# A change to a kernel

A Trainium2 kernel in raw Bass. Each change is traced through the code before it is run; then its result is given, and at the end why.

## The inputs

From the reference program:

~~~python
kernel_name = 'mk_xattn_seq_d4_seqx_r4_b56f73'
~~~

The reference program's inputs, by name, type and shape:

~~~text
x: float32 [4, 512, 512]
ctx_2048: float32 [4, 1601, 512]
mask_BxS2_bf1: bool [4, 1601]
mask_Bx1xSxS2_ff0: float32 [4, 1, 512, 1601]
mask_BxS2_ik0: int32 [4, 1601]
L0_xattn_ln1_w: float32 [512]
L0_xattn_ln1_b: float32 [512]
L0_xattn_ln2_w: float32 [512]
L0_xattn_ln2_b: float32 [512]
L0_xattn_maa_x: float32 [512]
L0_xattn_maa_w1: float32 [512, 160]
L0_xattn_maa_w2: float32 [5, 32, 512]
L0_xattn_maa_stack: float32 [5, 512]
L0_xattn_time_decay: float32 [512]
L0_xattn_decay_w1: float32 [512, 64]
L0_xattn_decay_w2: float32 [64, 512]
L0_xattn_faaaa: float32 [32, 16]
L0_xattn_Wr: float32 [512, 512]
L0_xattn_Wk: float32 [512, 512]
L0_xattn_Wv: float32 [512, 512]
L0_xattn_Wg: float32 [512, 512]
L0_xattn_Wo: float32 [512, 512]
L0_xattn_gn_w: float32 [512]
L0_xattn_gn_b: float32 [512]
L0_xattn_ffn_maa_k: float32 [512]
L0_xattn_ffn_maa_r: float32 [512]
L0_xattn_ffn_Wk: float32 [512, 512]
L0_xattn_ffn_Wr: float32 [512, 512]
L0_xattn_ffn_Wv: float32 [512, 512]
L1_xattn_Wq: float32 [512, 512]
L1_xattn_Wk: float32 [512, 512]
L1_xattn_Wv: float32 [512, 512]
L1_xattn_Wo: float32 [512, 512]
L1_xattn_ln_gamma: float32 [512]
L1_xattn_ln_beta: float32 [512]
L1_xattn_gate: float32 [1]
L2_xattn_Wq: float32 [512, 512]
L2_xattn_bq: float32 [512]
L2_xattn_Wk: float32 [512, 128]
L2_xattn_bk: float32 [128]
L2_xattn_Wv: float32 [512, 128]
L2_xattn_bv: float32 [128]
L2_xattn_Wo: float32 [512, 512]
L2_xattn_bo: float32 [512]
L2_xattn_gamma: float32 [512]
L2_xattn_beta: float32 [512]
L3_xattn_q_w: float32 [512, 512]
L3_xattn_q_b: float32 [512]
L3_xattn_kv_w: float32 [512, 1024]
L3_xattn_kv_b: float32 [1024]
L3_xattn_out_w: float32 [512, 512]
L3_xattn_out_b: float32 [512]
L3_xattn_postnorm_w: float32 [512]
L3_xattn_mlp_w1: float32 [512, 2048]
L3_xattn_mlp_b1: float32 [2048]
L3_xattn_mlp_w2: float32 [2048, 512]
L3_xattn_mlp_b2: float32 [512]
~~~

## The kernel

This version passes the check below. Parts that the changes do not touch are left out, as marked.

~~~python
from contextlib import ExitStack
import concourse.bass as bass
from concourse import mybir
F32, F16 = mybir.dt.float32, mybir.dt.float16
U8, I32 = mybir.dt.uint8, mybir.dt.int32
ALU, ACT, AX = mybir.AluOpType, mybir.ActivationFunctionType, mybir.AxisListType
P = 128
B, T, E = 4, 512, 512
C = E // P
S2 = 1601
KT = 512
FULL, TAIL = S2 // KT, S2 % KT
# ... lines 13 to 15 left out
class Phase:
    def __init__(self, nc, ctx, tag):
        self.nc, self.ctx, self.tag, self.sems = nc, ctx, tag, []
    def sb(self, name, shape, dt=F32):
        return self.ctx.enter_context(self.nc.sbuf_tensor(f"{self.tag}_{name}", shape, dt))
    def ps(self, name, shape, dt=F32):
        return self.ctx.enter_context(self.nc.psum_tensor(f"{self.tag}_{name}", shape, dt))
    def sem(self, name):
        s = self.ctx.enter_context(self.nc.semaphore(f"{self.tag}_{name}"))
        self.sems.append(s)
        return s
# ... lines 27 to 36 left out
        self.eng, self.sem, self.n = eng, sem, 0
# ... lines 38 to 43 left out
        self.nc, self.pe, self.psum, self.product, self.drained, self.j = nc, pe, psum, product, drained, 0
# ... lines 45 to 55 left out
        self.nc, self.act, self.psum, self.product, self.drained, self.j = nc, act, psum, product, drained, 0
# ... lines 57 to 62 left out
def load_weights(sp, sem, pairs):
    for dst, src in pairs:
        sp.dma_start(dst, src).then_inc(sem, 16)
    sp.wait_ge(sem, 16 * len(pairs))
def chunked(w):
    return w.rearrange("(c p) n -> p c n", p=P)
def column(v):
    return v
def setup(nc, ctx, w):
    ph = Phase(nc, ctx, "const")
# ... lines 73 to 81 left out
    with ExitStack() as short:
# ... lines 83 to 86 left out
        row1 = rows.sb("row1", [B, S2], F16)
        row3 = rows.sb("row3", [B, S2], F16)
        block = short.enter_context(nc.Block())
        @block.sync
        def _(sp):
            sp.dma_start(m8[:], w["mask1"]).then_inc(loaded, 16)
            sp.dma_start(m32[:], w["mask3"]).then_inc(loaded, 16)
            sp.dma_start(k["ident"][:], w["c_ident"]).then_inc(loaded, 16)
            sp.dma_start(k["head"][:], w["c_head"]).then_inc(loaded, 16)
            sp.wait_ge(made, 1)
            for name, row in (("km1", row1), ("km3", row3)):
                for g in range(w[name].shape[1]):
                    sp.dma_start(w[name][:, g, :], row[:]).then_inc(stored, 16)
            sp.wait_ge(stored, 16 * 2 * QUAD)
        @block.vector
        def _(dve):
            link = Chain(dve, step)
            link(nc.vector.memset(k["mean"][:], 1.0 / E))
            link(nc.vector.memset(k["ones"][:], 1.0))
            link(nc.vector.memset(k["eps5"][:], 1e-5))
            link(nc.vector.memset(k["eps6"][:], 1e-6))
            dve.wait_ge(loaded, 16 * 4)
            link(nc.vector.tensor_scalar(k["headmean"][:], k["head"][:], 1.0 / HS, None, ALU.mult))
            for m, row in ((m8, row1), (m32, row3)):
                link(nc.vector.tensor_copy(keep[:], m[:]))
                link(nc.vector.tensor_scalar(keep[:], keep[:], 0.0, MASKED, ALU.not_equal, ALU.mult))
                link(nc.vector.tensor_scalar(row[:], keep[:], MASKED, None, ALU.subtract))
            nc.vector.memset(m8[:], 0).then_inc(made, 1)
    ph.renew()
    return k
# ... lines 117 to 123 stand in the diff
        dw1 = ph.sb("dw1", [P, C, 64])
        dw2 = ph.sb("dw2", [64, E])
        lnw, lnb, mx, td = (ph.sb(n, [P, C]) for n in ("lnw", "lnb", "mx", "td"))
        stack = ph.sb("stack", [P, 5, C])
        prev = ph.sb("prev", [P, B, C])
# ... lines 129 to 138 stand in the diff
        psum = ph.ps("psum", [P, 8, T])
        small, product, drained, step = ph.sem("small"), ph.sem("product"), ph.sem("drained"), ph.sem("step")
        vrounded, vsplit, vstored = ph.sem("vrounded"), ph.sem("vsplit"), ph.sem("vstored")
        wloaded = {n: ph.sem(f"{n}_loaded") for n in ("w1", "w2", "dw", "Wk", "Wv", "Wr", "Wg")}
# ... lines 143 to 149 stand in the diff
        def order():
            yield 0, "mean", range(1)
            yield 0, "std", range(1)
            yield 0, "lora", range(2)
            yield 0, "mix10", range(2 * C)
            yield 0, "mix23", range(2 * C)
            for b in range(B):
                more = b + 1 < B
                yield b, "decay1", range(1)
                yield b, "key", range(C)
# ... lines 160 to 162 left out
                yield b, "value", range(C)
                if more:
                    yield b + 1, "std", range(1)
                yield b, "mix4", range(C)
                yield b, "recept", range(C)
                if more:
                    yield b + 1, "lora", range(2)
                yield b, "gate", range(0, 2)
                if more:
                    yield b + 1, "mix10", range(2 * C)
                yield b, "gate", range(2, C)
                if more:
                    yield b + 1, "mix23", range(2 * C)
            yield B - 1, "masks", range(1)
        ends, total = {}, 0
        for b, what, part in order():
            total += len(part)
            ends[b, what] = total
        def out_index(b, what):
            return 5 * b + list(OUTS).index(what)
        with nc.Block() as block:
            @block.sync
            def _(sp):
# ... lines 186 to 193 left out
                def load_weight(sem, dst, src):
                    sp.dma_start(dst, src).then_inc(wloaded[sem], 16)
                load_x(0)
                for dst, src in ((lnw, "ln1_w"), (lnb, "ln1_b"), (mx, "maa_x"), (td, "time_decay"), (stack, "maa_stack")):
                    sp.dma_start(dst[:], w[src]).then_inc(small, 16)
                sp.dma_start(prev[:], w["prev1"].rearrange("b p c -> p b c")).then_inc(small, 16)
                load_weight("w1", w1[:], chunked(w["maa_w1"]))
                load_weight("w2", w2[:], w["maa_w2"][0:P, :])
# ... lines 202 to 211 stand in the diff
                for b in range(B):
                    for what in OUTS:
# ... lines 214 to 218 left out
                        for _ in range({"value": 1, "recept": 1, "gate": 2}.get(what, 0)):
# ... lines 220 to 222 left out
                        if what == "recept" and b + 2 < B:
                            load_x(b + 2)
                        if what == "recept":
                            sp.wait_ge(vsplit, b + 1)
                            for name, part in (("s_vhi", vhi), ("s_vlo", vlo)):
                                sp.dma_start(w[name][b].rearrange("c p t -> p c t"), part[:]).then_inc(vstored, 16)
# ... lines 229 to 232 left out
                sp.wait_ge(vstored, 32 * B)
                sp.wait_ge(flagged, 16)
            @block.tensor
            def _(pe):
# ... lines 237 to 247 left out
                for b, what, part in order():
# ... lines 249 to 254 left out
                    elif what == "lora":
                        if b == 0:
                            pe.wait_ge(wloaded["w1"], 16)
# ... lines 258 to 260 left out
                    elif what == "mix10":
                        if b == 0:
                            pe.wait_ge(wloaded["w2"], 32)
                        pe.wait_ge(drained, ends[b, "lora"])
                        mix_two(1, 0)
                    elif what == "mix23":
                        mix_two(2, 3)
                    elif what == "mix4":
                        for c in part:
                            group([(w2g[:, c * P:(c + 1) * P], thg[:])])
# ... lines 271 to 277 stand in the diff
                        for o in part:
                            group([(dw2[:, o * P:(o + 1) * P], dh_[:])])
                    elif what == "masks":
                        pe.wait_ge(marked, 1)
                        group([(k["ones"][:], odd[:])], n=2 * PLANES)
# ... lines 283 to 295 stand in the diff
                        if b:
                            act.wait_ge(centred, b)
                        drain(mean[:], ACT.Identity)
# ... lines 299 to 301 left out
                        if b:
                            act.wait_ge(shifted, b)
                        drain(rstd[:], ACT.Sqrt, bias=k["eps5"][:])
# ... lines 305 to 322 stand in the diff
                        drain(dh_[:], ACT.Tanh, m=64)
                    elif what == "masks":
                        drain(count[:], ACT.Identity, n=2 * PLANES)
                    else:
# ... lines 327 to 332 stand in the diff
                        if what == "decay2":
                            for o in part:
                                drain(dst[:, o, :], ACT.Exp, bias=td[:, o:o + 1])
                            act.wait_ge(drained, ends[b, "decay2"])
# ... lines 337 to 351 stand in the diff
                    link(nc.vector.tensor_tensor(sq[:, 0:2, :], of[:, 0:2, :], of[:, 2:C, :], ALU.add))
                    nc.vector.tensor_tensor(sq[:, 0, :], sq[:, 0, :], sq[:, 1, :], ALU.add).then_inc(totalled, 1)
                def interpolate(b, i):
                    link(nc.vector.tensor_tensor(lerp[i][:], lerp[i][:], dx[b % 2][:], ALU.mult))
                    nc.vector.tensor_tensor(lerp[i][:], lerp[i][:], xn[b % 2][:, :, 1:], ALU.add).then_inc(mixed, 1)
                for b, what, part in order():
                    xb, xnb, dxb = x[b % 2], xn[b % 2], dx[b % 2]
                    if what == "mean":
# ... lines 360 to 362 left out
                        nc.vector.tensor_tensor(xb[:], xb[:], bc(mean[:], C), ALU.subtract).then_inc(centred, 1)
                    elif what == "std":
                        dve.wait_ge(drained, ends[b, "std"])
# ... lines 366 to 371 stand in the diff
                        for c in range(C):
                            link(nc.vector.tensor_scalar(xnb[:, c, 1:], xb[:, c, :], lnw[:, c:c + 1], lnb[:, c:c + 1],
                                                         ALU.mult, ALU.add))
                        link(nc.vector.tensor_tensor(dxb[:], xnb[:, :, 0:T], xnb[:, :, 1:], ALU.subtract))
                        if b:
                            dve.wait_ge(product, ends[b - 1, "lora"])
                        for c in range(C):
                            ins = nc.vector.scalar_tensor_tensor(u[:, c, :], dxb[:, c, :], mx[:, c:c + 1], xnb[:, c, 1:],
                                                                 ALU.mult, ALU.add)
# ... lines 381 to 393 stand in the diff
                            dve.wait_ge(ploaded[j % 2], 16 * (j // 2 + 1))
                            nc.vector.reduce_max(extremes[:, 2 * j:2 * j + 1], plane[j % 2][:], AX.X).then_inc(reduced, 1)
                            nc.vector.tensor_reduce(extremes[:, 2 * j + 1:2 * j + 2], plane[j % 2][:], AX.X, ALU.min).then_inc(reduced, 1)
# ... lines 397 to 400 left out
                    if (b, what) == (B - 1, "mix4"):
# ... lines 402 to 412 left out
def norm_products(k, pe, group, x, squares, squared, n=T):
# ... lines 414 to 416 left out
def norm_drains(nc, act, drain, mean, centred_x, squares, std, eps, centred, squared, n=T):
# ... lines 418 to 421 left out
def norm_steps(nc, dve, link, x, mean, centred_x, std, gamma, beta, out, drained, centred, mean_at, std_at, done, n=T):
    dve.wait_ge(drained, mean_at)
    nc.vector.tensor_tensor(centred_x[:, :, 0:n], x[:, :, 0:n], bc(mean[:, 0:n], C), ALU.subtract).then_inc(centred, 1)
# ... lines 425 to 427 left out
    link(nc.vector.tensor_tensor(centred_x[:, :, 0:n], centred_x[:, :, 0:n], bc(std[:, 0:n], C), ALU.mult))
    for c in range(C):
        nc.vector.tensor_scalar(out[:, c, 0:n], centred_x[:, c, 0:n], gamma[:, c:c + 1], beta[:, c:c + 1],
                                ALU.mult, ALU.add).then_inc(done, 1)
def split_store(sp, sem, w, name, b, rows, hi, lo, cols=slice(0, T)):
    n = cols.stop - cols.start if isinstance(cols, slice) else T
    for part, half in (("hi", hi), ("lo", lo)):
        dst = w[name + part].rearrange("(b c p) t -> b p c t", b=B, p=P)[b]
        sp.dma_start(dst[:, :, cols], half[:, :, 0:n]).then_inc(sem, 16)
def rwkv_outputs(nc, w, k):
    with ExitStack() as ctx:
        ph = Phase(nc, ctx, "ffn")
        W = {n: ph.sb(n, [P, C, E]) for n in ("Wo0", "ffn_Wk", "ffn_Wr", "ffn_Wv", "Wq1")}
# ... lines 441 to 443 left out
        gate, g, sq, o, dx, mk, mr, kk, rr, oq = (big(n) for n in ("gate", "g", "sq", "o", "dx", "mk", "mr", "kk", "rr", "oq"))
        xn, prev = ph.sb("xn", [P, C, T + 1]), ph.sb("prev", [P, B, C])
        mean, std, gstd = ph.sb("mean", [P, T]), ph.sb("std", [P, T]), ph.sb("gstd", [P, T])
        qhi, qlo = big("qhi", F16), big("qlo", F16)
        headcol, headrow = ph.sb("headcol", [P, 32]), ph.sb("headrow", [P, P])
        psum = ph.ps("psum", [P, 8, T])
        small, rows, product, drained, step = (ph.sem(n) for n in ("small", "rows", "product", "drained", "step"))
        wloaded = {n: ph.sem(f"{n}_loaded") for n in W}
        aloaded, xloaded, xstored = ([ph.sem(f"{n}{i}") for i in range(2)] for n in ("aloaded", "xloaded", "xstored"))
        gloaded, cleared, built = ph.sem("gloaded"), ph.sem("cleared"), ph.sem("built")
        gcentred, gsquared, inverted, gated, residual, totalled, centred, squared, mixed, relu2, done, rounded, halved, qstored = (
            ph.sem(n) for n in ("gcentred", "gsquared", "inverted", "gated", "residual", "totalled", "centred", "squared", "mixed",
                                "relu2", "done", "rounded", "halved", "qstored"))
        HEADS8 = P // HS
        def order():
# ... lines 459 to 465 left out
            for b in range(B):
                more = b + 1 < B
                yield b, "key", range(C)
                if more:
                    yield b + 1, "gstd", range(1)
                yield b, "gate", range(C)
                if more:
                    yield b + 1, "gspread", range(C)
                yield b, "value", range(C)
# ... lines 475 to 485 left out
        ends, count = {}, 0
        for b, what, part in order():
            count += len(part)
            ends[b, what] = count
        with nc.Block() as block:
            @block.sync
            def _(sp):
# ... lines 493 to 496 left out
                def load_gate(b):
                    if b:
                        sp.wait_ge(gated, b)
                    sp.dma_start(gate[:], w["s_g"][b].rearrange("c p t -> p c t")).then_inc(gloaded, 16)
# ... lines 501 to 505 left out
                def load_weight(n):
                    sp.dma_start(W[n][:], chunked(w[n])).then_inc(wloaded[n], 16)
# ... lines 508 to 515 left out
                load_weight("Wo0")
                load_x(0)
                load_att(1)
                for n in ("ffn_Wk", "ffn_Wr", "ffn_Wv", "Wq1"):
                    load_weight(n)
# ... lines 521 to 536 left out
            def _(pe):
                group = Banks(nc, pe, psum, product, drained)
                def project(b, weight, src, part):
                    if b == 0:
                        pe.wait_ge(wloaded[weight], 16)
# ... lines 542 to 562 left out
                for b, what, part in order():
# ... lines 564 to 580 left out
                    elif what == "key":
                        pe.wait_ge(mixed, C * (2 * b + 1))
                        project(b, "ffn_Wk", mk, part)
                    elif what == "gate":
                        pe.wait_ge(mixed, C * (2 * b + 2))
# ... lines 586 to 593 left out
            def _(act):
# ... lines 595 to 600 left out
                for b, what, part in order():
# ... lines 602 to 616 left out
                    elif what == "out":
                        if b:
                            act.wait_ge(mixed, 2 * C * b)
                        for c in part:
                            drain(o[:, c, :], ACT.Identity)
                    elif what == "mean":
                        if b:
                            act.wait_ge(mixed, 2 * C * b)
# ... lines 625 to 629 left out
                    elif what == "key":
                        if b:
                            act.wait_ge(product, ends[b - 1, "value"])
# ... lines 633 to 646 left out
                    else:
                        act.wait_ge(done, b + 1)
                        for c in part:
                            drain(oq[:, c, :], ACT.Identity, scale=32 ** -0.5)
# ... lines 651 to 656 left out
            def _(dve):
# ... lines 658 to 666 left out
                for b, what, part in order():
# ... lines 668 to 671 left out
                    if what == "gmean":
                        nc.vector.tensor_tensor(a[:], a[:], g[:], ALU.subtract).then_inc(gcentred, 1)
# ... lines 674 to 676 left out
                    elif what == "gspread":
# ... lines 678 to 683 left out
                        nc.vector.tensor_tensor(a[:], a[:], gate[:], ALU.mult).then_inc(gated, 1)
# ... lines 685 to 689 left out
                    elif what == "mean":
                        nc.vector.tensor_tensor(o[:], xb[:], bc(mean[:], C), ALU.subtract).then_inc(centred, 1)
                        dve.wait_ge(squared, b + 1)
                        total_chunks(sq)
                    elif what == "std":
                        dve.wait_ge(squared, b + 1)
                        if b:
                            dve.wait_ge(mixed, 2 * C * b)
# ... lines 698 to 704 left out
                        if b:
                            dve.wait_ge(product, ends[b - 1, "gate"])
                        for m, dst in (("ffn_maa_k", mk), ("ffn_maa_r", mr)):
                            for c in range(C):
                                nc.vector.scalar_tensor_tensor(dst[:, c, :], dx[:, c, :], vec[m][:, c:c + 1],
                                                               xn[:, c, 1:], ALU.mult, ALU.add).then_inc(mixed, 1)
                    elif what == "key":
                        nc.vector.tensor_tensor(kk[:], kk[:], kk[:], ALU.mult).then_inc(relu2, 1)
# ... lines 713 to 715 left out
                    else:
# ... lines 717 to 719 left out
                        nc.vector.tensor_tensor(qlo[:], oq[:], qhi[:], ALU.subtract).then_inc(halved, 1)
        ph.renew()
WSCALE = 32.0
class Halves:
    def __init__(self, hi, lo):
        self.hi, self.lo = hi, lo
    def __getitem__(self, at):
        return Halves(self.hi[at], self.lo[at])
def split_pairs(pairs):
    return [p for l, r in pairs for p in ((l.hi, r.hi), (l.hi, r.lo), (l.lo, r.hi))]
# ... lines 730 to 761 left out
    if what in ("mean", "std"):
# ... lines 763 to 766 left out
def scan_and_keys(nc, w, k):
    with ExitStack() as ctx:
        ph = Phase(nc, ctx, "scan")
# ... lines 770 to 774 left out
        ends, when, cost, count = {}, {}, {}, 0
        for t, what, m in group_order(tiles):
# ... lines 777 to 781 left out
        for t, what, m in group_order(tiles):
# ... lines 783 to 786 left out
        def end(t, what, m=None):
# ... lines 788 to 796 left out
        S = [ph.sb(f"states{i}", [P, T + 1]) for i in range(SR)]
# ... lines 798 to 800 left out
        W = {n: Halves(ph.sb(n + "h", [P, C, m], F16), ph.sb(n + "l", [P, C, m], F16))
# ... lines 802 to 806 left out
        hi, lo = ([ph.sb(f"{n}{i}", [P, C, KT], F16) for i in range(2)] for n in ("hi", "lo"))
# ... lines 808 to 825 left out
        product, drained, copied = ph.sem("product"), ph.sem("drained"), ph.sem("copied")
        staged, whigh, wlow = [ph.sem(f"staged{i}") for i in range(6)], ph.sem("whigh"), ph.sem("wlow")
# ... lines 828 to 832 left out
        vstored = [ph.sem(f"valstored{i}") for i in range(4)]
# ... lines 834 to 841 left out
        with nc.Block() as block:
            @block.sync
            def _(sp):
# ... lines 845 to 857 left out
                def stage(j):
                    if j == 5:
                        sp.wait_ge(wlow, 3)
                    sp.dma_start(stages[j][1], chunked(w[stages[j][0]])).then_inc(staged[j], 16)
                def load_x(t):
                    if t.t == 1:
                        sp.wait_ge(wlow, 5)
# ... lines 865 to 867 left out
                def keys_out(t, nth, name, hi_, lo_):
                    sp.wait_ge(halves, 3 * t.t + nth)
                    for part, half in (("hi", hi_), ("lo", lo_)):
                        dst = rows_of(w[name + part], t.b)
                        sp.dma_start(dst[:, :, t.t0:t.t0 + t.n], half[:, :, 0:t.n]).then_inc(kstored[name], 16)
                def value_out(t, name, m, buf, sem):
                    sp.wait_ge(drained, end(t.t, name, m))
                    d = HS if name == "v2" else P
                    dst = w[name].rearrange("(b g) s d -> b s g d", b=B)[t.b, t.t0 + m * P:t.t0 + m * P + t.width[m]]
                    sp.dma_start(dst, buf[m][0:t.width[m]].rearrange("p (g d) -> p g d", d=d)).then_inc(sem, 16)
# ... lines 878 to 925 left out
                for half in stored:
                    sp.wait_ge(half, 16 * B * C // 2)
                for n in kstored:
                    sp.wait_ge(kstored[n], 32 * len(tiles))
                for m in range(4):
                    of = sum(1 for t in tiles if m < len(t.width))
                    sp.wait_ge(v2stored[m], 16 * of)
                    sp.wait_ge(vstored[m], 32 * of)
            @block.tensor
            def _(pe):
# ... lines 936 to 960 left out
                def group(pairs, m=P, n=KT):
                    nonlocal made
                    if made >= CR:
                        pe.wait_ge(drained, made - CR + 1)
                    for i, (left, right) in enumerate(pairs):
                        ins = nc.tensor.matmul(psum[0:m, made % CR, 0:n], left, right, start=i == 0, stop=i == len(pairs) - 1)
                    ins.then_inc(product, 1)
                    made += 1
# ... lines 969 to 976 left out
                def keys():
                    for t, what, m in group_order(tiles):
# ... lines 979 to 985 left out
                        elif what == "k2":
                            if t.t == 0:
                                pe.wait_ge(wlow, 4)
# ... lines 989 to 997 left out
                        elif what == "k1":
                            if m == 0:
                                pe.wait_ge(asplit, t.t + 1)
                                if t.t == 0:
                                    pe.wait_ge(wlow, 6)
# ... lines 1003 to 1022 left out
            def _(act):
# ... lines 1024 to 1029 left out
                def drain(out, func, m=P, n=KT, also=None, **kw):
                    nonlocal at
                    act.wait_ge(product, at + 1)
                    if also is not None:
                        nc.scalar.activation(also, psum[0:m, at % CR, 0:n], func, **kw).then_inc(copied, 1)
                    nc.scalar.activation(out, psum[0:m, at % CR, 0:n], func, **kw).then_inc(drained, 1)
                    at += 1
                def weight_high(j):
                    name, stage = stages[j]
                    act.wait_ge(staged[j], 16)
                    nc.scalar.activation(W[name].hi[:], stage, ACT.Identity, scale=WSCALE).then_inc(whigh, 1)
# ... lines 1041 to 1071 left out
                def keys():
# ... lines 1073 to 1083 left out
                    for t in tiles:
# ... lines 1085 to 1090 left out
                        drain(k2hi[:, 0, 0:n], ACT.Identity, n=n, also=k2f[:, 0, 0:n], scale=1.0 / WSCALE, bias=vec["bk2"][:])
                        for m, wd in enumerate(t.width):
# ... lines 1093 to 1095 left out
                            drain(v2[m][0:wd], ACT.Identity, m=wd, n=P, scale=1.0 / WSCALE)
# ... lines 1097 to 1099 left out
                        else:
                            act.wait_ge(wlow, 6)
                        for o in range(C):
# ... lines 1103 to 1106 left out
                            drain(hi[0][:, o, 0:n], ACT.Identity, n=n, also=kf[:, o, 0:n], scale=1.0 / WSCALE, bias=vec["k_b3"][:, o:o + 1])
# ... lines 1108 to 1110 left out
                        for m, wd in enumerate(t.width):
                            yield when[t.t, "v3", m] + 1
                            if t.t:
                                act.wait_ge(vstored[m], 32 * sum(1 for s in tiles[:t.t] if m < len(s.width)))
                            drain(v[m][0:wd], ACT.Identity, m=wd, n=E, scale=1.0 / WSCALE)
# ... lines 1116 to 1124 left out
                        for o in range(C):
                            yield when[t.t, "k1", o] + 1
                            drain(hi[1][:, o, 0:n], ACT.Identity, n=n, also=kf[:, o, 0:n], scale=1.0 / WSCALE)
                            if o == 2 and after:
                                square(after)
                        for m, wd in enumerate(t.width):
                            yield when[t.t, "v1", m] + 1
                            act.wait_ge(vstored[m], 32 * sum(1 for s in tiles[:t.t] if m < len(s.width)) + 16)
# ... lines 1133 to 1191 left out
            def _(dve):
# ... lines 1193 to 1236 left out
                def weight_low(j):
                    name, stage = stages[j]
                    dve.wait_ge(whigh, j + 1)
                    nc.vector.scalar_tensor_tensor(W[name].lo[:], stage, WSCALE, W[name].hi[:], ALU.mult, ALU.subtract).then_inc(wlow, 1)
# ... lines 1241 to 1314 left out
def attention(nc, w, k, layer, add=False):
# ... lines 1316 to 1337 left out
    with ExitStack() as ctx:
        ph = Phase(nc, ctx, f"att{layer}{'m' if add else ''}")
# ... lines 1340 to 1368 left out
                def _(dve):
                    for i in range(NB):
                        nc.vector.memset(Q[i][:], 0.0).then_inc(cleared, 1)
                        nc.vector.memset(K[i][:], 0.0).then_inc(cleared, 1)
                @block.sync
                def _(sp):
                    sp.wait_ge(cleared, 2 * NB)
                    moves = []
                    for i in range(NB):
                        moves.append((K[i][MROW:MROW + 1], w["c_k"][0:KH * NK].rearrange("(o h s) -> o h s", o=1, h=KH)))
                        moves.append((Q[i][STACK:STACK + 1], w["c_q"].rearrange("(o h s) -> o h s", o=1, h=QUAD)))
                        if WITH_ONES:
                            moves.append((V[i][:, :, HS:2 * HS], w["c_ones"][:, 0:NT]))
                    if add:
                        full = NT - 1
                        moves.append((mask[:], w["mask2"][b].rearrange("(c p) s -> p c s", p=P)))
                        moves.append((mask_t[:, 0:full], w["mask2_t"][b][0:full * P].rearrange("(c p) t -> p c t", p=P)))
                        moves.append((mask_t[0:NK - full * P, full], w["mask2_t"][b][full * P:NK]))
                    load_weights(sp, fixed, moves)
# ... lines 1388 to 1409 left out
        def run(j, steps, left=None):
# ... lines 1411 to 1417 left out
            with nc.Block() as block:
# ... lines 1419 to 1562 left out
                def _(pool):
                    for g in range(0 if BANKS == 1 else steps * NT):
                        s, kt = g // NT, g % NT
                        if kt == 0:
                            continue
                        kw = min(P, NK - kt * P)
                        if kt == 1 and s >= 2:
                            pool.wait_ge(denom, s - 1)
                        for h in range(PH):
                            n = s * PADDS + (kt - 1) * PH + h
                            pool.wait_ge(exped, g * QUAD + h + 1)
                            if kt > 1:
                                pool.wait_ge(padded, n - PH + 1)
                            so_far = prob[(g - 1) % NP] if kt == 1 else acc[s % 2]
                            nc.gpsimd.tensor_tensor(acc[s % 2][0:kw, h, :], so_far[0:kw, h, :], prob[g % NP][0:kw, h, :],
                                                    ALU.add).then_inc(padded, 1)
                @block.vector
                def _(dve):
# ... lines 1581 to 1606 left out
                    for s, (p2, p1, _) in enumerate(plan):
                        def pass1():
                            for u in range(UNITS):
# ... lines 1610 to 1613 left out
                                dst, src = part[:, h * C + c, piece:piece + 1], scores1[:, n % RING1, 0:k1 - k0]
# ... lines 1615 to 1726 left out
        ph = Phase(nc, ctx, f"att{layer}")
# ... lines 1728 to 1938 left out
                def drain(s):
                    i = s % 2
                    act.wait_ge(mixdone, (s + 1) * NT)
                    if s >= 2:
                        act.wait_ge(normed, s - 1)
                    nc.scalar.activation(sums_sb[i][:], sums[:], ACT.Identity).then_inc(sumsout, 1)
                    act.wait_ge(dendone, (s + 1) * COUNTS)
                    if s >= 2:
                        act.wait_ge(gathered, 80 * (s - 1))
                    nc.scalar.activation(den_sb[i][:], den[:], ACT.Identity).then_inc(denout, 1)
# ... lines 1949 to 2060 left out
def queries_and_grouped(nc, w, k):
# ... lines 2062 to 2085 left out
    ends = {}
    for e, (what, b) in enumerate(order()):
        ends[what, b] = (e + 1) * C
# ... lines 2089 to 2096 left out
    with ExitStack() as ctx:
        ph = Phase(nc, ctx, "att2")
# ... lines 2099 to 2110 left out
        W = {n: ph.sb(n, [P, C, E]) for n in ("Wo1", "Wq2")}
        bq, gate = ph.sb("bq", [P, C]), ph.sb("gate", [P, 1])
# ... lines 2113 to 2118 left out
        small, wloaded = ph.sem("small"), [ph.sem(f"wloaded{i}") for i in range(2)]
        product, drained, step = ph.sem("product"), ph.sem("drained"), ph.sem("step")
# ... lines 2121 to 2348 left out
                def drain(s):
                    i = s % 2
                    act.wait_ge(mixdone, (s + 1) * NT)
                    if s >= 2:
                        act.wait_ge(normed, s - 1)
                        act.wait_ge(gathered, 16 * (s - 1))
                    nc.scalar.activation(sums_sb[i][:], sums[:], ACT.Identity).then_inc(sumsout, 1)
# ... lines 2356 to 2401 left out
            def _(pool):
                def normalise(s):
                    i = s % 2
                    pool.wait_ge(broadcast, 16 * (s + 1))
                    pool.wait_ge(sumsout, s + 1)
                    if s >= 2:
                        pool.wait_ge(stored[i], 16 * QUAD * (s // 2))
                    nc.gpsimd.tensor_tensor(out[i][:], sums_sb[i][:], spread[:], ALU.mult).then_inc(normed, 1)
                for s in range(N):
                    normalise(s)
# ... lines 2412 to 2494 left out
def between_1_2(nc, w, k):
    with ExitStack() as ctx:
        ph = Phase(nc, ctx, "mid1")
        W = {n: ph.sb(n, [P, C, E]) for n in ("Wo1", "Wq2")}
        bq, gate = ph.sb("bq", [P, C]), ph.sb("gate", [P, 1])
# ... lines 2500 to 2503 left out
        small, wloaded = ph.sem("small"), [ph.sem(f"wloaded{i}") for i in range(2)]
        product, drained, step = ph.sem("product"), ph.sem("drained"), ph.sem("step")
# ... lines 2506 to 2514 left out
        ends, count = {}, 0
        for what, b in order():
# ... lines 2517 to 2545 left out
            def _(pe):
                group = Banks(nc, pe, psum, product, drained)
                for what, b in order():
                    if what == "out":
                        if b == 0:
                            pe.wait_ge(wloaded[0], 16)
                        pe.wait_ge(oloaded[b], 16)
                        for i in range(C):
                            group([(W["Wo1"][:, c, i * P:(i + 1) * P], o[b][:, c, :]) for c in range(C)])
                    else:
                        if b == 0:
                            pe.wait_ge(wloaded[1], 16)
                        pe.wait_ge(added, b + 1)
                        for i in range(C):
                            group([(W["Wq2"][:, c, i * P:(i + 1) * P], x[b][:, c, :]) for c in range(C)])
            @block.scalar
            def _(act):
                drain = Drains(nc, act, psum, product, drained)
                act.wait_ge(small, 32)
                nc.scalar.activation(gate[:], gate[:], ACT.Tanh).then_inc(step, 1)
                nc.scalar.activation(bq[:], bq[:], ACT.Identity, scale=HS ** -0.5).then_inc(step, 1)
                act.wait_ge(step, 2)
                for what, b in order():
                    if what == "out":
                        if b:
                            act.wait_ge(added, b)
                        for c in range(C):
                            drain(y[:, c, :], ACT.Identity, scale=gate[:])
                    else:
                        if b:
                            act.wait_ge(halved, b)
                            act.wait_ge(qstored, 32 * b)
                        for c in range(C):
                            drain(q[:, c, :], ACT.Identity, scale=HS ** -0.5, bias=bq[:, c:c + 1])
                        act.wait_ge(drained, ends["query", b])
                        nc.scalar.activation(qhi[:], q[:], ACT.Identity).then_inc(rounded, 1)
            @block.vector
            def _(dve):
                for what, b in order():
                    dve.wait_ge(drained, ends[what, b])
                    if what == "out":
                        dve.wait_ge(xloaded[b], 16)
                        nc.vector.tensor_tensor(x[b][:], x[b][:], y[:], ALU.add).then_inc(added, 1)
                    else:
                        dve.wait_ge(rounded, b + 1)
                        if b:
                            dve.wait_ge(qstored, 32 * b)
                        nc.vector.tensor_tensor(qlo[:], q[:], qhi[:], ALU.subtract).then_inc(halved, 1)
        ph.renew()
def latents_and_attention(nc, w, k):
# ... lines 2596 to 2638 left out
    ends, count = {}, 0
    for what, b, *part in order():
        count += 1 if what in ("mean", "std") else len(part[0]) if part else C
        ends[what, b] = count
# ... lines 2643 to 2650 left out
    with ExitStack() as ctx:
        ph = Phase(nc, ctx, f"att{layer}")
# ... lines 2653 to 2658 left out
        with ExitStack() as first:
            mid = Phase(nc, first, "mid2")
            split = lambda n, shape: Halves(mid.sb(n + "h", shape, F16), mid.sb(n + "l", shape, F16))
            W = {n: split(n, [P, C, E]) for n in ("Wo2", "q_w3", "k_w3", "v_w3")}
# ... lines 2663 to 2665 left out
            hi, lo = ([mid.sb(f"{n}{i}", [P, C, T], F16) for i in range(2)] for n in ("hi", "lo"))
# ... lines 2667 to 2685 left out
        small, product, drained, step = ph.sem("small"), ph.sem("product"), ph.sem("drained"), ph.sem("step")
        wloaded = {n: ph.sem(f"{n}_loaded") for n in W}
        whigh, wlow, ohigh, osplit, yscaled, xhigh, xsplit = (
            ph.sem(n) for n in ("whigh", "wlow", "ohigh", "osplit", "yscaled", "xhigh", "xsplit"))
# ... lines 2690 to 2693 left out
        qstored, kstored, vstored = ph.sem("qstored"), ph.sem("kstored"), ph.sem("valstored")
# ... lines 2695 to 2708 left out
        with nc.Block() as block:
            @block.sync
            def _(sp):
# ... lines 2712 to 2722 left out
                def store_values(b):
                    sp.wait_ge(drained, ends["value", b])
                    for i in range(C):
                        dst = w["vx"].rearrange("(b g) s d -> b s g d", b=B)[b, i * P:(i + 1) * P]
# ... lines 2727 to 2913 left out
                def group(pairs):
                    nonlocal issued, j
                    if j >= RING0:
                        pe.wait_ge(drained, j - RING0 + 1)
                    for i, (left, right) in enumerate(pairs):
                        ins = nc.tensor.matmul(lower[:, j % RING0, :], left, right, start=i == 0, stop=i == len(pairs) - 1)
                    ins.then_inc(product, 1)
                    while issued < pieces_at(j):
                        next(one)
                        issued += 1
                    j += 1
# ... lines 2925 to 2974 left out
            def _(act):
                def drain(s):
                    i = s % 2
                    act.wait_ge(mixdone, (s + 1) * NT)
                    if s >= 2:
                        act.wait_ge(normed, s - 1)
                    nc.scalar.activation(sums_sb[i][:], sums[:], ACT.Identity).then_inc(sumsout, 1)
                    act.wait_ge(dendone, (s + 1) * COUNTS)
                    if s >= 2:
                        act.wait_ge(gathered, 80 * (s - 1))
                    nc.scalar.activation(den_sb[i][:], den[:], ACT.Identity).then_inc(denout, 1)
# ... lines 2986 to 3007 left out
                def weight_high(j):
                    n, stage = stages[j]
                    act.wait_ge(wloaded[n], 16)
                    nc.scalar.activation(W[n].hi[:], stage[:], ACT.Identity, scale=WSCALE).then_inc(whigh, 1)
# ... lines 3012 to 3134 left out
            def _(dve):
# ... lines 3136 to 3156 left out
                def weight_low(j):
                    n, stage = stages[j]
                    dve.wait_ge(whigh, j + 1)
                    nc.vector.scalar_tensor_tensor(W[n].lo[:], stage[:], WSCALE, W[n].hi[:], ALU.mult, ALU.subtract).then_inc(wlow, 1)
# ... lines 3161 to 3240 left out
def final(nc, w, k, out):
    with ExitStack() as ctx:
        ph = Phase(nc, ctx, "mlp")
# ... lines 3244 to 3246 left out
        half = lambda n, shape: Halves(ph.sb(n + "h", shape, F16), ph.sb(n + "l", shape, F16))
# ... lines 3248 to 3256 left out
        small, product, drained, step = ph.sem("small"), ph.sem("product"), ph.sem("drained"), ph.sem("step")
        staged = [ph.sem(f"staged{i}") for i in range(2)]
        whigh, wlow = ph.sem("whigh"), ph.sem("wlow")
# ... lines 3260 to 3282 left out
        ends, count = {}, 0
        for b, what, part in order():
            count += len(part)
            ends[b, what] = count
        with nc.Block() as block:
# ... lines 3288 to 3342 left out
            def _(act):
                j = 0
                def drain(out, func, then=True, **kw):
                    nonlocal j
                    act.wait_ge(product, j + 1)
                    ins = nc.scalar.activation(out, psum[:, j % 8, :], func, **kw)
                    if then:
                        ins.then_inc(drained, 1)
                        j += 1
                    return ins
                def weight_high(n):
                    act.wait_ge(staged[n % 2], 16 * (n // 2 + 1))
                    nc.scalar.activation(pieces[n][0].hi[:], stage[n % 2][:], ACT.Identity, scale=WSCALE).then_inc(whigh, 1)
# ... lines 3356 to 3396 left out
            def _(dve):
                link = Chain(dve, step)
                def weight_low(n):
                    dve.wait_ge(whigh, n + 1)
                    nc.vector.scalar_tensor_tensor(pieces[n][0].lo[:], stage[n % 2][:], WSCALE, pieces[n][0].hi[:],
                                                   ALU.mult, ALU.subtract).then_inc(wlow, 1)
# ... lines 3403 to 3533 left out
~~~

## The check

Each version is built for the chip and then run in the instruction-level simulator with its race detector on. The run must end, and the outputs must be finite and agree with the reference within bounds. A version can fail by a data race, a semaphore race, a deadlock, NaN or inf, wrong values, a read of memory that it has not written, or a refusal by the build. The simulator fills memory that was never written with NaN and refuses most reads of bytes that still belong to an earlier tile.

## Change 1, to the kernel above

~~~diff
--- before.py
+++ after.py
@@ -117,7 +117,7 @@
 def rwkv_inputs(nc, w, k):
     with ExitStack() as ctx:
         ph = Phase(nc, ctx, "mix")
-        W = {n: ph.sb(n, [P, C, E]) for n in ("Wr", "Wk", "Wv", "Wg")}
+        W = {n: Halves(ph.sb(n + "h", [P, C, E], F16), ph.sb(n + "l", [P, C, E], F16)) for n in ("Wk", "Wv", "Wr", "Wg")}
         w1 = ph.sb("w1", [P, C, 160])
         w2 = ph.sb("w2", [P, E])
         w2g = ph.sb("w2g", [32, E])
@@ -129,10 +129,15 @@
         x, dx, y = ([ph.sb(f"{n}{i}", [P, C, T]) for i in range(2)] for n in ("x", "dx", "y"))
         xn = [ph.sb(f"xn{i}", [P, C, T + 1]) for i in range(2)]
         u, sq = ph.sb("u", [P, C, T]), ph.sb("sq", [P, C, T])
-        lerp = [ph.sb(f"lerp{i}", [P, C, T]) for i in range(5)]
+        lerp = [ph.sb(f"lerp{i}", [P, C, T]) for i in range(4)]
+        lerp.append(lerp[0])
+        half = [Halves(ph.sb(f"half{i}h", [P, C, T], F16), ph.sb(f"half{i}l", [P, C, T], F16)) if i in (0, 2, 3) else None
+                for i in range(4)]
+        half.append(half[2])
+        vhi, vlo = half[0].hi, half[0].lo
+        raw = {"Wk": y[0][:], "Wv": y[1][:], "Wr": dx[1][:], "Wg": xn[1][:, :, 0:E]}
         mean, rstd = ph.sb("mean", [P, T]), ph.sb("rstd", [P, T])
         th, thg, dh_ = ph.sb("th", [P, T]), ph.sb("thg", [32, T]), ph.sb("dh", [64, T])
-        vhi, vlo = ph.sb("vhi", [P, C, T], F16), ph.sb("vlo", [P, C, T], F16)
         plane = [ph.sb(f"plane{i}", [P, S2]) for i in range(2)]
         extremes, odd, count = (ph.sb(n, [P, 2 * B * C]) for n in ("extremes", "odd", "count"))
         seen, flag = ph.sb("seen", [P, 1]), ph.sb("flag", [P, 1], I32)
@@ -143,7 +148,9 @@
         xloaded, stored, ploaded = ([ph.sem(f"{n}{i}") for i in range(2)] for n in ("xloaded", "stored", "ploaded"))
         centred, squared, totalled, shifted, mixed, decayed, reduced, marked, made, flagged = (
             ph.sem(n) for n in ("centred", "squared", "totalled", "shifted", "mixed", "decayed", "reduced", "marked", "made", "flagged"))
-        ORDER = (1, 0, 2, 3, 4)
+        whigh, wlow, keyround, keyhalf, round234, half234 = (
+            ph.sem(n) for n in ("whigh", "wlow", "keyround", "keyhalf", "round234", "half234"))
+        ORDER = (0, 1, 2, 3, 4)
         OUTS = {"key": (0, "s_k", "Wk"), "decay2": (1, "s_w", None), "value": (2, "s_v", "Wv"), "recept": (3, "s_r", "Wr"),
                 "gate": (4, "s_g", "Wg")}
         PLANES = B * C
@@ -202,10 +209,10 @@
                 load_weight("w2", w2g[:], w["maa_w2"][P:P + 32, :])
                 load_weight("dw", dw1[:], chunked(w["decay_w1"]))
                 load_weight("dw", dw2[:], w["decay_w2"])
-                load_weight("Wk", W["Wk"][:], chunked(w["Wk0"]))
+                load_weight("Wk", raw["Wk"], chunked(w["Wk0"]))
                 load_x(1)
                 for n in ("Wv", "Wr", "Wg"):
-                    load_weight(n, W[n][:], chunked(w[n + "0"]))
+                    load_weight(n, raw[n], chunked(w[n + "0"]))
                 load_plane(0)
                 load_plane(1)
                 planes = 2
@@ -271,7 +278,7 @@
                     elif what == "decay1":
                         if b == 0:
                             pe.wait_ge(wloaded["dw"], 32)
-                        pe.wait_ge(mixed, 5 * b + 1)
+                        pe.wait_ge(mixed, 5 * b + 2)
                         group([(dw1[:, c, :], lerp[1][:, c, :]) for c in range(C)], m=64)
                     elif what == "decay2":
                         pe.wait_ge(drained, ends[b, "decay1"])
@@ -283,13 +290,28 @@
                     else:
                         i, _, weight = OUTS[what]
                         if b == 0:
-                            pe.wait_ge(wloaded[weight], 16)
-                        pe.wait_ge(mixed, 5 * b + ORDER.index(i) + 1)
+                            pe.wait_ge(wlow, list(W).index(weight) + 1)
+                        if i == 0:
+                            pe.wait_ge(keyhalf, b + 1)
+                        else:
+                            pe.wait_ge(half234, 3 * b + i - 1)
                         for o in part:
-                            group([(W[weight][:, c, o * P:(o + 1) * P], lerp[i][:, c, :]) for c in range(C)])
+                            group(split_pairs([(W[weight][:, c, o * P:(o + 1) * P], half[i][:, c, :]) for c in range(C)]))
             @block.scalar
             def _(act):
                 drain = Drains(nc, act, psum, product, drained)
+                def weight_high(n):
+                    act.wait_ge(wloaded[n], 16)
+                    nc.scalar.activation(W[n].hi[:], raw[n], ACT.Identity, scale=WSCALE).then_inc(whigh, 1)
+                def lerp_high(b, i):
+                    act.wait_ge(mixed, 5 * b + ORDER.index(i) + 1)
+                    if i == 4:
+                        act.wait_ge(product, ends[b, "value"])
+                    elif b:
+                        act.wait_ge(product, ends[b - 1, {0: "key", 2: "gate", 3: "recept"}[i]])
+                        if i == 0:
+                            act.wait_ge(vstored, 32 * b)
+                    nc.scalar.activation(half[i].hi[:], lerp[i][:], ACT.Identity).then_inc(round234 if i else keyround, 1)
                 act.wait_ge(small, 16 * 6)
                 for b, what, part in order():
                     if what == "mean":
@@ -305,18 +327,25 @@
                     elif what == "lora":
                         if b:
                             act.wait_ge(product, ends[b - 1, "mix4"])
+                        else:
+                            for n in W:
+                                weight_high(n)
                         drain(th[:], ACT.Tanh)
                         drain(thg[:], ACT.Tanh, m=32)
                     elif what in ("mix10", "mix23"):
                         pair = (1, 0) if what == "mix10" else (2, 3)
-                        if b:
-                            act.wait_ge(product, max(ends[b - 1, n] for n in (("decay1", "key") if what == "mix10" else ("value", "recept"))))
+                        if b and what == "mix10":
+                            act.wait_ge(product, ends[b - 1, "decay1"])
+                            act.wait_ge(half234, 3 * b)
+                        elif b:
+                            act.wait_ge(half234, 3 * b - 1)
+                        if what == "mix23":
+                            lerp_high(b, 0)
                         for c in range(C):
                             for i in pair:
                                 drain(lerp[i][:, c, :], ACT.Identity, bias=stack[:, i, c:c + 1])
                     elif what == "mix4":
-                        if b:
-                            act.wait_ge(product, ends[b - 1, "gate"])
+                        act.wait_ge(keyhalf, b + 1)
                         for c in part:
                             drain(lerp[4][:, c, :], ACT.Identity, bias=stack[:, 4, c:c + 1])
                     elif what == "decay1":
@@ -327,6 +356,8 @@
                         n = out_index(b, what)
                         if n >= 2 and part.start == 0:
                             act.wait_ge(stored[n % 2], 16 * (n // 2))
+                        elif n == 1:
+                            act.wait_ge(wlow, 2)
                             if what == "gate":
                                 act.wait_ge(vsplit, b + 1)
                         dst = y[n % 2]
@@ -337,15 +368,24 @@
                             nc.scalar.activation(dst[:], dst[:], ACT.Exp, scale=-1.0).then_inc(decayed, 1)
                         else:
                             for o in part:
-                                drain(dst[:, o, :], ACT.Silu if what == "gate" else ACT.Identity)
+                                drain(dst[:, o, :], ACT.Silu if what == "gate" else ACT.Identity, scale=1.0 / WSCALE)
+                                for i in {("key", 0): (2,), ("key", C - 1): (3,), ("recept", 2): (4,)}.get((what, o), ()):
+                                    lerp_high(b, i)
                             if what == "value":
                                 act.wait_ge(drained, ends[b, "value"])
-                                if b:
-                                    act.wait_ge(vstored, 32 * b)
                                 nc.scalar.activation(vhi[:], dst[:], ACT.Identity).then_inc(vrounded, 1)
+            @block.gpsimd
+            def _(pool):
+                for b in range(B):
+                    for i in (2, 3, 4):
+                        pool.wait_ge(round234, 3 * b + i - 1)
+                        nc.gpsimd.tensor_tensor(half[i].lo[:], lerp[i][:], half[i].hi[:], ALU.subtract).then_inc(half234, 1)
             @block.vector
             def _(dve):
                 link = Chain(dve, step)
+                def weight_low(n):
+                    dve.wait_ge(whigh, list(W).index(n) + 1)
+                    nc.vector.scalar_tensor_tensor(W[n].lo[:], raw[n], WSCALE, W[n].hi[:], ALU.mult, ALU.subtract).then_inc(wlow, 1)
                 dve.wait_ge(small, 16 * 6)
                 planes = 0
                 def total_chunks(of):
@@ -366,6 +406,8 @@
                         dve.wait_ge(squared, b + 1)
                         if b >= 2:
                             dve.wait_ge(mixed, 5 * (b - 1))
+                        elif b:
+                            dve.wait_ge(wlow, 4)
                         link(nc.vector.tensor_copy(xnb[:, :, 0], prev[:, b, :]))
                         link(nc.vector.reciprocal(rstd[:], rstd[:]))
                         link(nc.vector.tensor_tensor(xb[:], xb[:], bc(rstd[:], C), ALU.mult))
@@ -381,13 +423,19 @@
                             link(ins) if c < C - 1 else ins.then_inc(shifted, 1)
                     elif what == "recept":
                         dve.wait_ge(vrounded, b + 1)
-                        if b:
-                            dve.wait_ge(vstored, 32 * b)
                         nc.vector.tensor_tensor(vlo[:], y[out_index(b, "value") % 2][:], vhi[:], ALU.subtract).then_inc(vsplit, 1)
                     elif what in ("mix10", "mix23", "mix4"):
                         dve.wait_ge(drained, ends[b, what])
-                        for i in {"mix10": (1, 0), "mix23": (2, 3), "mix4": (4,)}[what]:
+                        for i in {"mix10": (0, 1), "mix23": (2, 3), "mix4": (4,)}[what]:
                             interpolate(b, i)
+                        if what == "mix10":
+                            dve.wait_ge(keyround, b + 1)
+                            if b:
+                                dve.wait_ge(product, ends[b - 1, "key"])
+                            nc.vector.tensor_tensor(half[0].lo[:], lerp[0][:], half[0].hi[:], ALU.subtract).then_inc(keyhalf, 1)
+                    elif b == 0 and what in ("lora", "decay1"):
+                        for n in {"lora": ("Wk", "Wv", "Wr"), "decay1": ("Wg",)}[what]:
+                            weight_low(n)
                     if what == "mix4" or b and what in ("mean", "mix23"):
                         more = PLANES if (b, what) == (B - 1, "mix4") else planes + (2 if what == "mix4" else 1)
                         for j in range(planes, more):
~~~

### Trace

1. The diff in order.
 - `W` becomes fp16 `Halves`, ordered Wk, Wv, Wr, Wg.
 - `lerp` has 4 tiles plus the alias `lerp[4] = lerp[0]`. `half` 0, 2, 3 are new, with `half[4] = half[2]`. `vhi`/`vlo` alias `half[0]`. `raw` aliases y[0], y[1], dx[1], xn[1].
 - Six semaphores are added and `ORDER` becomes (0,1,2,3,4).
 - SP loads weights into `raw`.
 - PE decay1 waits for mixed 5b+2. The projections wait for `wlow` and `keyhalf`/`half234`, and use three products per pair.
 - ACT gains `weight_high` and `lerp_high`, new waits at lora, mix10, mix23 and mix4, an `elif n == 1` branch, scaled drains, and loses the vstored wait at value.
 - A Pool block subtracts the low halves.
 - DVE gains `weight_low`, a wlow wait at std, the keyhalf step, and loses the vstored wait at recept.

2. Space, per partition. W is 4 × 2 × 4096 = 32768, as before. w1 2560, w2 2048, w2g 2048, dw1 1024, dw2 2048 make 9728. x, dx, y: 49152. xn: 2 × 8208 = 16416. u, sq: 16384. lerp: 32768. half: 24576. mean, rstd: 4096. th, thg, dh: 6144. Planes: 12808. lnw to td 64, stack 80, prev 64, extremes/odd/count 384, seen/flag 8 make 600. The sum is 205440, against about 212992 usable. The const phase's tiles are partly in left-out lines, so 7552 bytes remain for them. The five visible wide ones are at most a few hundred bytes each if 128 columns. No overflow is shown.

3. Do the raw weights survive until both halves are made? Wk in y[0]: the first key drain needs a product, and PE waits `wlow, list(W).index(weight) + 1` = 1. Wv in y[1]: decay2 at b=0 has n=1 and waits wlow 2. Wr and Wg in dx[1], xn[1]: the first std(1) writes follow `dve.wait_ge(wlow, 4)`. DVE issues wlow 1 to 3 at lora(0) and 4 at decay1(0), after whigh 1 to 4 from ACT at lora(0). ACT waits only for loads there. This closes.

4. Does sharing lerp[0] with lerp[4] clash? For b=0, mix4 drains wait keyhalf 1, which DVE raises after reading lerp[0]; ACT's own `lerp_high(0, 0)` precedes keyround, hence keyhalf. For b=1, mix10 drains wait half234 3, Pool's read of lerp[4]. For b=3 the value is 9. lerp[1] waits for product decay1, and lerp[2], lerp[3] for half234 3b-1 = 2, 5, 8. Closed by those waits.

5. The halves. half[0].hi for b waits product key(b-1) and vstored 32b, so the value store has read both. Its low half on DVE follows keyround. vhi at value(b) follows drained value(b), so the key products are done; vlo follows vrounded. half[4] overwrites half[2] after product value(b), and those products required Pool's i=2 low half. half[2] for b+1 waits product gate(b), half[3] product recept(b). Pool writes `.lo` only after round234, which ACT raises after those waits. Every operand on Pool is SBUF. The removed vstored waits are thereby carried by keyround.

6. Could the new waits form a cycle? DVE stops in mix10(b) for keyround b+1. ACT reaches mix23(b) after gate 2:C of b-1 and the mix10 drains. The gate drains need PE products from half[4], made by ACT at recept o=2 and by Pool, and `lerp_high(b, 0)` at mix23 needs mixed 5b+1, raised before the stop. No cycle appears.

7. The `elif` hunk. Before the change the nested lines were: `if n >= 2 and part.start == 0:`, then the stored wait, then `if what == "gate": act.wait_ge(vsplit, b + 1)`. Afterwards the gate test sits inside `elif n == 1:`. n = 5b + index, so n == 1 only at b=0, decay2. There `what` is never "gate". The vsplit wait in ACT is never executed.

8. Did it protect anything? Value has n = 5b+2, gate n = 5b+4, so both use y of the same parity. At b=0 both use y[0]. DVE at recept reads `y[out_index(b, "value") % 2]`, y[0], to make vlo. ACT at gate writes `dst = y[0]` through `drain(dst[:, o, :], ...)`. This is a write after read across two engines.

9. Does another chain order them? ACT's gate(0) waits `stored[0]` 32: the stores of key and value. SP issues the value store before it reaches `sp.wait_ge(vsplit, b + 1)`, which comes under recept, so that count says nothing of vlo. ACT's product wait: gate products need half234 3 and wlow 4. half234 3 comes from Pool after round234 3, and that from ACT after mixed 5. DVE raises mixed 5 in mix4, which stands before recept in `order()`, so it precedes the vlo read. wlow 4 is older still. The lora(1) products between recept and gate depend on std(1), also before mix4. ACT next meets a DVE signal later than vlo at mix23(1) (`mixed` 6) or mix10 drains, both after gate 0:2.

10. Middle and last trips: b=1 has value n=7, gate n=9, stored[1] 64, covering outputs 1, 3, 5, 7; again the value store only. b=3 has value 17, gate 19, both y[1], stored[1] 144, covering outputs 1 to 17, with no vsplit. All four iterations lack an edge from the DVE read to the ACT write. Program order cannot help, since the Trainium skill states that engines run in parallel and synchronise only through semaphores.

11. Weighing. The aliases of weights, lerps and halves are each closed by a wait, and no deadlock or refusal is shown. The missing edge is present on every trip: the first gate drain into a `y` tile against the DVE subtraction reading that same tile. Values may well come out right if DVE happens to be early, but the accesses are unordered. The forecast is a data race report at the b=0 gate drain.

Verdict before the run: it fails with a data race (chance of passing: 4 in 100).

### Result

The version failed with a data race.

~~~text
RaceCondition: Single-core race (core 0)
WRITE(mix_y0) without proper synchronization with prior op READ(mix_y0) which is DVE instruction #68, but this WRITE is only synchronized with DVE instructions through #63.
Prior Instruction I-1977 : DVE TensorTensor wait:S[mix_vrounded]>=1 out=[dt.float16@mix_half0l_set:[[2048, 128], [1, 2048]]] in=[dt.float32@mix_y0_set:[[2048, 128], [1, 2048]], dt.float16@mix_half0h_set:[[2048, 128], [1, 2048]]] op=AluOpType.subtract  update:S[mix_vsplit]++1
Current Instruction I-1479 : ACT Activation wait:S[mix_product]>=46 out=[dt.float32@mix_y0_set:[[2048, 128], [1, 512]]] in=[dt.float32@mix_psum_set+2560:[[4096, 128], [1, 512]], 0, 0.03125, 0] func=ActivationFunctionType.Silu  update:S[mix_drained]++1
~~~

## Trying a fix

Steps 7 to 10 found it: DVE instruction #68 is the `vlo` subtraction reading `mix_y0`, and I-1479 is the Silu drain overwriting it. DVE is synchronised only through #63. The repair puts the `vsplit` wait back under the `n >= 2` test, ahead of the new `elif n == 1`.

~~~diff
--- before.py
+++ after.py
@@ -357,8 +357,8 @@
                         if n >= 2 and part.start == 0:
                             act.wait_ge(stored[n % 2], 16 * (n // 2))
+                            if what == "gate":
+                                act.wait_ge(vsplit, b + 1)
                         elif n == 1:
                             act.wait_ge(wlow, 2)
-                            if what == "gate":
-                                act.wait_ge(vsplit, b + 1)
                         dst = y[n % 2]
                         if what == "decay2":
~~~

ACT now waits for `vsplit` b + 1 before the first gate drain of every b, and the later gate part follows it on ACT. No cycle arises: DVE's subtraction needs `vrounded` b + 1, raised at value, and mix4, whose drains come before gate. The `wlow` 2 wait still guards `y[1]`. Space and counts are unchanged. What remains is a second fault hidden behind the first, in the halves, aliases or left-out lines; the traced waits close for them. Chance of passing: 90 in 100.

The patched version passed the check.

The run confirms that the restored wait orders the gate drain after the subtraction and that no second fault shows in the check; the patched version was not run on a chip. The patch cures the fault. It gives up only the unordered overlap of the two accesses to `y`, and the split weights, the shared tiles and the Pool block all stay. No run tested those hunks alone.

## Why change 1 failed

The deciding rule, from the Trainium skill's architecture page and applied by the message, is that engines are ordered only by semaphores. Before the change, the vsplit wait stood under `if n >= 2 and part.start == 0:`. Every gate output has n of at least 4, so the wait was issued at part 0 of each b and ordered the write after the read.

A chip could be harmed too: ACT may overwrite the value before DVE has read it, leaving a wrong low half (not run).

The trace in hindsight. The forecast was right. Steps 7 to 9 decided it.

One phrase in step 9 is not borne out: "at mix23(1) (`mixed` 6) or mix10 drains". The printed ACT waits before the mix10(1) drains are product decay1(0) and half234 3, neither later than the subtraction; the first later DVE signal in print is `mixed` 6. The finding does not depend on it.

The numbers 32, 64, 144 and the 205440 bytes recount correctly. Step 2 leaves the const phase's left-out tiles open; a built program at least settles the space. The patched version, differing from the failing one only in the moved wait, settles the cycle and aliasing doubts of steps 3 to 6 for the simulator alone.

To carry over. When a new `elif` is inserted above a nested wait, evaluate the nested condition under its new parent for every index that needs the wait. Then check whether any other semaphore chain orders the read that the wait protected, since a wait on a DMA store covers a second reader on DVE only where that store is itself ordered after the read; here the value store is not.
